# A change to a kernel

A Trainium2 kernel in raw Bass. Each change is traced through the code before it is run; then its result is given, and at the end why.

## The inputs

The reference program's inputs, by name, type and shape:

~~~text
x: float32 [16, 128, 128]
fside_Bx1x1024x16_0: float32 [16, 1, 128, 16]
cond_1024: float32 [16, 128]
L0_cond_W: float32 [128, 128]
L0_cond_fc_bias: float32 [128]
L0_ffn_W1: float32 [512, 128]
L0_ffn_b1: float32 [512]
L0_ffn_W2: float32 [128, 512]
L0_ffn_b2: float32 [128]
L1_cond_Wxz: float32 [128, 128]
L1_cond_bxz: float32 [128]
L1_cond_Whz: float32 [128, 128]
L1_cond_bhz: float32 [128]
L1_cond_Wxr: float32 [128, 128]
L1_cond_bxr: float32 [128]
L1_cond_Whr: float32 [128, 128]
L1_cond_bhr: float32 [128]
L1_cond_Wxh: float32 [128, 128]
L1_cond_bxh: float32 [128]
L1_cond_Whh: float32 [128, 128]
L1_cond_bhh: float32 [128]
L1_cond_Whq: float32 [128, 128]
L1_cond_bhq: float32 [128]
L1_ffn_router_w: float32 [32, 128]
L1_ffn_router_b: float32 [32]
L1_ffn_weights1: float32 [32, 128, 32]
L1_ffn_bias1: float32 [32, 32]
L1_ffn_weights2: float32 [32, 32, 128]
L1_ffn_bias2: float32 [32, 128]
~~~

## The kernel

This version passes the check below. Parts that the changes do not touch are left out, as marked.

~~~python
from contextlib import ExitStack
import numpy as np
import concourse.bass as bass
from concourse import mybir
F32 = mybir.dt.float32
BF16 = mybir.dt.bfloat16
F16 = mybir.dt.float16
U32 = mybir.dt.uint32
ALU = mybir.AluOpType
ACT = mybir.ActivationFunctionType
AX = mybir.AxisListType
B, T, C = 16, 128, 128
R = 16
FF = 4 * C
NF = FF // C
E, HE = 32, 32
NE = E * HE // 128
STEPS = 16
K = T // STEPS
N = STEPS * B
EPS = 1e-5
EXPERT_STEPS = dict(logits=2, best=3, choice=4, penalties=5, turn=6, hidden=7)
LAST_STEPS = dict(logits=2, best=2, choice=3, penalties=3, turn=4, hidden=5)
PRE_GROUPS = [range(0, 4), range(4, 8), range(8, 12), range(12, 14), range(14, 16)]
LOW_RANK_SCALE = 1.0 / (C * R)
KEEP_WARM = 6
OFF = 1e30
V_FC, V_COND, V_B1, V_B2, V_BHQ, V_E1 = 0, 1, 1 + B, 1 + B + NF, 2 + B + NF, 3 + B + NF
NV = V_E1 + NE
WXR, WXZ, WXH, WHR, WHZ, WHH, WHQ = range(7)
GATES = 3
def cols(k, n=N):
    return slice(k * n, (k + 1) * n) if isinstance(k, int) else bass.ds(k * n, n)
def build(nc, xT, vT, early, vectors, ffn, gru, gate_bias, consts, expand, router,
          w1, w2, bias1, bias2, outT):
    ctx = ExitStack()
    with ctx:
        def sb(name, shape, dt=F32):
            return ctx.enter_context(nc.sbuf_tensor(name, shape, dt))
        def bank(name):
            return ctx.enter_context(nc.psum_tensor(name, [128, 512], F32))
        def sem(name):
            return ctx.enter_context(nc.semaphore(name))
# ... lines 44 to 47 left out
        ffn_sb = sb("ffn_sb", [128, 2, FF])
        gru_sb = sb("gru_sb", [128, 7, C])
        gb_sb = sb("gb_sb", [3, 2, GATES, C])
        const_sb = sb("const_sb", [128, 128 + 96 + 3])
        expand_sb = sb("expand_sb", [E, NE * 128])
# ... lines 53 to 60 left out
        g = sb("g", [128, T * B])
        g_hi = sb("g_hi", [128, T * B], F16)
        g_lo = sb("g_lo", [128, T * B], F16)
        ones = sb("ones", [128, 128])
        ones3 = sb("ones3", [3, N], BF16)
        asum = sb("asum", [128, 2])
        gam = sb("gam", [128, 2])
        thr = sb("thr", [128, 2])
        nthr = sb("nthr", [128, 2])
        below = sb("below", [128, 2, FF], F16)
        wq16 = sb("wq16", [128, 2, FF], F16)
        wq = sb("wq", [128, 2, FF])
        gsum = sb("gsum", [3, GATES * C])
        gres = sb("gres", [3, 2, GATES * C])
        gpart = sb("gpart", [3, 2, GATES * C], BF16)
        gpick = sb("gpick", [3, 4, GATES * C], BF16)
        gbias3 = sb("gbias3", [3, GATES * C], BF16)
        gru_hi = sb("gru_hi", [128, WHQ, C], F16)
        gru_lo = sb("gru_lo", [128, WHQ, C], F16)
        w1_hi = sb("w1_hi", [128, NE * 128], F16)
        w1_lo = sb("w1_lo", [128, NE * 128], F16)
        w2_hi = sb("w2_hi", [128, NE, C], F16)
        w2_lo = sb("w2_lo", [128, NE, C], F16)
        router_hi = sb("router_hi", [128, E], F16)
        router_lo = sb("router_lo", [128, E], F16)
        ident = sb("ident", [128, 128], BF16)
        expand_off = sb("expand_off", [E + 3, NE * 128], BF16)
        b1res = sb("b1res", [1, 2, NE * 128])
        b1part = sb("b1part", [1, 3, NE * 128], BF16)
        b2res = sb("b2res", [96, 2, C])
        b2part = sb("b2part", [96, 3, C], BF16)
        b2pick = sb("b2pick", [96, 2, C], BF16)
        bias2_3 = sb("bias2_3", [96, C], BF16)
        x1 = sb("x1", [128, T * B])
        x1_hi = sb("x1_hi", [128, N], F16)
        x1_lo = sb("x1_lo", [128, N], F16)
        hid = sb("hid", [128, 2, N])
        hid_hi = sb("hid_hi", [128, 4, N], F16)
        hid_lo = sb("hid_lo", [128, 4, N], F16)
        hist = sb("hist", [128, 2, N])
        y_sb = sb("y_sb", [128, N])
        y_hi = sb("y_hi", [128, N], F16)
        y_lo = sb("y_lo", [128, N], F16)
        lg = sb("lg", [128, 2, E])
        top = sb("top", [128, 2, 8])
# ... lines 106 to 110 left out
        y_last = sb("y_last", [128, 2, 128])
        y_last_hi = sb("y_last_hi", [128, 2, 128], F16)
        y_last_lo = sb("y_last_lo", [128, 2, 128], F16)
        lg_last = sb("lg_last", [128, 2, E])
        top_last = sb("top_last", [128, 2, 8])
        idx_last = sb("idx_last", [128, 2, 8], U32)
        pen_last = sb("pen_last", [128, 2, 96], BF16)
        penT_last = sb("penT_last", [E + 3, 2, 128], BF16)
        maskT_last = sb("maskT_last", [96, 2, 128], BF16)
        hid_last_hi = sb("hid_last_hi", [128, 2, NE, 128], F16)
        hid_last_lo = sb("hid_last_lo", [128, 2, NE, 128], F16)
        r_sb = sb("r_sb", [128, 2, B])
        z_sb = sb("z_sb", [128, 2, B])
        cand = sb("cand", [128, 2, B])
        keep = sb("keep", [128, 2, B])
        rh = sb("rh", [128, 2, B])
        zh = sb("zh", [128, 2, B])
        m = sb("m", [128, 2, B])
        rh_p = sb("rh_p", [128, 2, 2, B], F16)
        zh_p = sb("zh_p", [128, 2, 2, B], F16)
        m_p = sb("m_p", [128, 2, 2, B], F16)
        R_bank = [bank("R0"), bank("R1")]
        ZH_bank = [bank("ZH0"), bank("ZH1")]
        F_bank = [bank("F0"), bank("F1")]
        O_bank = bank("O")
        L_bank = bank("L")
        vv_bank = [F_bank[0], F_bank[1], R_bank[0], R_bank[1]]
        pre_bank = [ZH_bank[0], ZH_bank[1], O_bank, L_bank, R_bank[0]]
        maskT_ps = L_bank[:, 320:320 + N // 2].bitcast(BF16)
        last_hid_bank = [R_bank[0], ZH_bank[0], F_bank[0], F_bank[1]]
        last_out_bank = [R_bank[1], ZH_bank[1]]
        x_in = [sem(f"x_in{i}") for i in range(4)]
        v_first_in = sem("v_first_in")
        v_in, early_in, vec_in, ffn_in, gru_in = (sem(n) for n in
            ("v_in", "early_in", "vec_in", "ffn_in", "gru_in"))
        gb_in, const_in, expand_in, router_in, w1_in, w2_in, b2_in = (sem(n) for n in
            ("gb_in", "const_in", "expand_in", "router_in", "w1_in", "w2_in", "b2_in"))
        ones_set = sem("ones_set")
        vv_mm, weff_made, pre_mm, pre_made, g_made = (sem(n) for n in
            ("vv_mm", "weff_made", "pre_mm", "pre_made", "g_made"))
        bias_made, asum_made, gamma_mm, thr_step, below_made, wq_made = (sem(n) for n in
            ("bias_made", "asum_made", "gamma_mm", "thr_step", "below_made", "wq_made"))
        gb_step, b2_step, ident_made, expand_made = (sem(n) for n in
            ("gb_step", "b2_step", "ident_made", "expand_made"))
        ffn_hid_mm, ffn_relu, ffn_out_mm, x1_made = (sem(n) for n in
            ("ffn_hid_mm", "ffn_relu", "ffn_out_mm", "x1_made"))
        proj_mm = sem("proj_mm")
        whq_mm, y2_made, logit_mm, logits_made, top_made, idx_made, pen_made = (sem(n) for n in
            ("whq_mm", "y2_made", "logit_mm", "logits_made", "top_made", "idx_made", "pen_made"))
        turn_mm, masks_made, exp_hid_mm, exp_relu, exp_out_mm, res_made, out_sent = (sem(n) for n in
            ("turn_mm", "masks_made", "exp_hid_mm", "exp_relu", "exp_out_mm", "res_made", "out_sent"))
        r_mm, z_mm, cand_mm = sem("r_mm"), sem("z_mm"), sem("cand_mm")
        r_made, z_made, cand_made = sem("r_made"), sem("z_made"), sem("cand_made")
        keep_made, h_made = sem("keep_made"), sem("h_made")
        rh_full, zh_full, m_full = sem("rh_full"), sem("zh_full"), sem("m_full")
        rh_hi, zh_hi, m_hi = sem("rh_hi"), sem("zh_hi"), sem("m_hi")
        rh_lo, zh_lo, m_lo = sem("rh_lo"), sem("zh_lo"), sem("m_lo")
        gru_hi_made, gru_lo_made = sem("gru_hi_made"), sem("gru_lo_made")
        wq16_made, ffn0_out = sem("wq16_made"), sem("ffn0_out")
        w1_hi_made, w2_hi_made, router_hi_made, w_lo_made = (sem(n) for n in
            ("w1_hi_made", "w2_hi_made", "router_hi_made", "w_lo_made"))
        g_hi_made, g_lo_made, x1_hi_made, x1_lo_made = (sem(n) for n in
            ("g_hi_made", "g_lo_made", "x1_hi_made", "x1_lo_made"))
        ffn_hi, ffn_lo, exp_hi, exp_lo, y_hi_made, y_lo_made = (sem(n) for n in
            ("ffn_hi", "ffn_lo", "exp_hi", "exp_lo", "y_hi_made", "y_lo_made"))
        b1_in, b1_step, b1_rows, b1_ones = (sem(n) for n in ("b1_in", "b1_step", "b1_rows", "b1_ones"))
        last_y_mm, last_y, last_y_hi, last_y_lo, last_logit_mm, last_logits, last_top, last_idx = (
            sem("last_" + n) for n in ("y_mm", "y", "y_hi", "y_lo", "logit_mm", "logits", "top", "idx"))
        last_pen, last_turn_mm, last_masks, last_hid_mm, last_hi, last_lo, last_out_mm, last_res, last_sent = (
            sem("last_" + n) for n in ("pen", "turn_mm", "masks", "hid_mm", "hi", "lo", "out_mm", "res", "sent"))
        block = ctx.enter_context(nc.Block())
        def hist_col(par, t):
            if t < 0:
                par, t = 1 - par, STEPS - 1
            return hist[:, par, t * B:(t + 1) * B]
        @block.sync
        def _(sp):
# ... lines 188 to 195 left out
            def store(f, par):
                sp.wait_ge(res_made, f + 1)
                sp.dma_start(outT[:, cols(f)], res[:, par, :]).then_inc(out_sent, 16)
                sp.wait_ge(out_sent, 16 * f + 48)
# ... lines 200 to 211 left out
        def _(pool):
# ... lines 213 to 216 left out
            def g_low(n):
                pool.wait_ge(g_hi_made, n)
                nc.gpsimd.tensor_tensor(g_lo[:, cols(n)], g[:, cols(n)], g_hi[:, cols(n)],
                                        ALU.subtract).then_inc(g_lo_made, 1)
            def x1_low(n):
                pool.wait_ge(x1_hi_made, n)
                nc.gpsimd.tensor_tensor(x1_lo[:], x1[:, cols(n)], x1_hi[:], ALU.subtract).then_inc(x1_lo_made, 1)
            def ffn_low(n, j):
                pool.wait_ge(ffn_hi, (n - 1) * NF + j + 1)
                nc.gpsimd.tensor_tensor(hid_lo[:, j, :], hid[:, j % 2, :], hid_hi[:, j, :],
                                        ALU.subtract).then_inc(ffn_lo, 1)
            def expert_low(q, c):
                pool.wait_ge(exp_hi, q * NE + c + 1)
                nc.gpsimd.tensor_tensor(hid_lo[:, c % 4, :], hid[:, c % 2, :], hid_hi[:, c % 4, :],
                                        ALU.subtract).then_inc(exp_lo, 1)
            pool.wait_ge(gb_in, 16)
            pool.wait_ge(const_in, 16)
# ... lines 234 to 239 left out
            pool.wait_ge(gb_step, 2)
            t_t(gres[:, 0, :], gsum[:], gpart[:, 0, :], ALU.subtract).then_inc(gb_step, 1)
            pool.wait_ge(gb_step, 3)
            t_s(gpart[:, 1, :], gres[:, 0, :], 0.0, None, ALU.add).then_inc(gb_step, 1)
            pool.wait_ge(gb_step, 4)
            t_t(gres[:, 1, :], gres[:, 0, :], gpart[:, 1, :], ALU.subtract).then_inc(gb_step, 1)
            t_s(gpick[:, 0, :], gpart[:, 0, :], pick[0:3, 0:1], None, ALU.mult).then_inc(gb_step, 1)
            t_s(gpick[:, 1, :], gpart[:, 1, :], pick[0:3, 1:2], None, ALU.mult).then_inc(gb_step, 1)
            pool.wait_ge(gb_step, 7)
            t_s(gpick[:, 2, :], gres[:, 1, :], pick[0:3, 2:3], None, ALU.mult).then_inc(gb_step, 1)
            t_t(gpick[:, 3, :], gpick[:, 0, :], gpick[:, 1, :], ALU.add).then_inc(gb_step, 1)
            pool.wait_ge(gb_step, 9)
            t_t(gbias3[:], gpick[:, 2, :], gpick[:, 3, :], ALU.add).then_inc(gb_step, 1)
            g_low(1)
            def chunk(k, first, experts, ffn, more_g):
                if ffn:
                    for j in range(NF):
# ... lines 257 to 260 left out
                if first:
                    for hi_made, full, hi, lo in ((w1_hi_made, w1_sb[:], w1_hi[:], w1_lo[:]),
                                                  (w2_hi_made, w2_sb[:], w2_hi[:], w2_lo[:]),
                                                  (router_hi_made, router_sb[:, 0, :], router_hi[:], router_lo[:])):
                        pool.wait_ge(hi_made, 1 if hi_made is router_hi_made else 2)
                        nc.gpsimd.tensor_tensor(lo, full, hi, ALU.subtract).then_inc(w_lo_made, 1)
                if experts:
                    for c in range(NE):
# ... lines 269 to 279 left out
        def _(act):
            act.dma_start(wt_sb[:], early).then_inc(early_in, 16)
            act.dma_start(vec[:], vectors).then_inc(vec_in, 16)
            act.dma_start(ffn_sb[:], ffn).then_inc(ffn_in, 16)
            act.dma_start(gru_sb[:], gru).then_inc(gru_in, 16)
            act.dma_start(expand_sb[:], expand).then_inc(expand_in, 16)
            act.dma_start(w1_sb[:], w1).then_inc(w1_in, 16)
            def ffn_hidden_relu(n, j):
                act.wait_ge(ffn_hid_mm, n * NF + j + 1)
                if j >= 2:
                    if isinstance(n, int) and n == 0:
                        act.wait_ge(ffn0_out, j - 1)
                    else:
                        act.wait_ge(ffn_lo, (n - 1) * NF + j - 1)
                nc.scalar.activation(hid[:, j % 2, :], F_bank[j % 2][:, 0:N], ACT.Relu,
                                     bias=vec[:, V_B1 + j:V_B1 + j + 1]).then_inc(ffn_relu, 1)
            def ffn_hidden_high(n, j):
                nc.scalar.activation(hid_hi[:, j, :], F_bank[j % 2][:, 0:N], ACT.Relu,
                                     bias=vec[:, V_B1 + j:V_B1 + j + 1]).then_inc(ffn_hi, 1)
            def y_evacuate(q):
                act.wait_ge(whq_mm, q + 1)
                nc.scalar.activation(y_sb[:], L_bank[:, 0:N], ACT.Identity,
                                     bias=vec[:, V_BHQ:V_BHQ + 1]).then_inc(y2_made, 1)
            def expert_relu(q, c):
                act.wait_ge(exp_hid_mm, q * NE + c + 1)
                if c >= 2:
                    act.wait_ge(exp_lo, q * NE + c - 1)
                nc.scalar.activation(hid[:, c % 2, :], F_bank[c % 2][:, 0:N], ACT.Relu,
                                     bias=vec[:, V_E1 + c:V_E1 + c + 1]).then_inc(exp_relu, 1)
            def last_y_evacuate(h):
                act.wait_ge(last_y_mm, h + 1)
                nc.scalar.activation(y_last[:, h, :], L_bank[:, 0:128], ACT.Identity,
                                     bias=vec[:, V_BHQ:V_BHQ + 1]).then_inc(last_y, 1)
            def last_relu(h, c):
                act.wait_ge(last_hid_mm, h * NE + c + 2)
                nc.scalar.activation(hid_last_hi[:, h, c:c + 2, :],
                                     last_hid_bank[c // 2][:, 0:256].rearrange("p (c n) -> p c n", c=2),
                                     ACT.Relu).then_inc(last_hi, 1)
# ... lines 318 to 323 left out
            def gru_chunk(k, par, experts, ffn, last=False):
                at = LAST_STEPS if last else EXPERT_STEPS
                for t in range(STEPS):
                    p = t % 2
                    act.wait_ge(r_mm, k * STEPS + t + 1)
                    nc.scalar.activation(r_sb[:, p, :], R_bank[par][:, t * B:(t + 1) * B],
                                         ACT.Sigmoid).then_inc(r_made, 1)
                    act.wait_ge(z_mm, k * STEPS + t + 1)
                    nc.scalar.activation(z_sb[:, p, :], ZH_bank[par][:, t * B:(t + 1) * B],
                                         ACT.Sigmoid).then_inc(z_made, 1)
                    if experts and t == 1:
                        y_evacuate(k - 1)
                    if last and t == 9:
                        last_y_evacuate(0)
                    act.wait_ge(cand_mm, k * STEPS + t + 1)
                    nc.scalar.activation(cand[:, p, :], ZH_bank[par][:, N + t * B:N + (t + 1) * B],
                                         ACT.Tanh).then_inc(cand_made, 1)
# ... lines 341 to 359 left out
        def _(dve):
            def x1_evacuate(n):
                if isinstance(n, int) and n == 0:
                    dve.wait_ge(ffn0_out, NF)
                else:
                    dve.wait_ge(ffn_out_mm, n)
                nc.vector.scalar_tensor_tensor(
                    out=x1[:, cols(n)].rearrange("p (t b) -> p t b", b=B),
                    in0=O_bank[:, 0:N].rearrange("p (t b) -> p t b", b=B),
                    scalar=vec[:, V_B2:V_B2 + 1],
                    in1=x_sb[:, :, cols(n, STEPS)].rearrange("p b t -> p t b"),
                    op0=ALU.add, op1=ALU.add).then_inc(x1_made, 1)
            def logits(q):
                dve.wait_ge(logit_mm, q + 1)
                nc.vector.tensor_tensor(
                    lg[:], L_bank[:, N:N + 2 * E].rearrange("p (i e) -> p i e", i=2),
                    router_sb[:, 1:2, :].broadcast_to([128, 2, E]), ALU.add).then_inc(logits_made, 1)
            def best_logit(q):
                for i in range(2):
                    nc.vector.max(top[:, i, :], lg[:, i, :]).then_inc(top_made, 1)
            def best_expert(q):
                for i in range(2):
                    nc.vector.max_index(idx[:, i, :], top[:, i, :], lg[:, i, :]).then_inc(idx_made, 1)
            def penalties(q):
                dve.wait_ge(idx_made, 2 * q + 2)
                for i in range(2):
                    nc.vector.tensor_scalar(pen[:, i, :], const_sb[:, 128:224], idx[:, i, 0:1], 1.0,
                                            ALU.is_equal, ALU.subtract).then_inc(pen_made, 1)
            def masks(q):
                dve.wait_ge(turn_mm, q + 1)
                nc.vector.tensor_copy(penT[:], maskT_ps[0:E, :]).then_inc(masks_made, 1)
                nc.vector.tensor_scalar(maskT[:], maskT_ps[0:96, :], 1.0, None, ALU.add).then_inc(masks_made, 1)
            def finish(f, par):
                dve.wait_ge(exp_out_mm, f * NE + NE)
                dve.wait_ge(out_sent, 16 * f + 16)
                nc.vector.scalar_tensor_tensor(out=res[:, par, :], in0=O_bank[:, 0:N], scalar=0.0,
                                               in1=x1[:, cols(f)], op0=ALU.max,
                                               op1=ALU.add).then_inc(res_made, 1)
            def g_high(n):
                nc.vector.tensor_scalar(g_hi[:, cols(n)], g[:, cols(n)], 1.0, None, ALU.mult).then_inc(g_hi_made, 1)
            def x1_high(n):
                dve.wait_ge(x1_made, n + 1)
                nc.vector.tensor_scalar(x1_hi[:], x1[:, cols(n)], 1.0, None, ALU.mult).then_inc(x1_hi_made, 1)
            def y_high(q):
                dve.wait_ge(y2_made, q + 1)
                nc.vector.tensor_copy(y_hi[:], y_sb[:]).then_inc(y_hi_made, 1)
            def y_low(q):
                dve.wait_ge(y_hi_made, q + 1)
                nc.vector.tensor_tensor(y_lo[:], y_sb[:], y_hi[:], ALU.subtract).then_inc(y_lo_made, 1)
            def expert_high(q, c):
                dve.wait_ge(exp_relu, q * NE + c + 1)
                if c >= 4:
                    dve.wait_ge(exp_out_mm, q * NE + c - 3)
                nc.vector.tensor_copy(hid_hi[:, c % 4, :], hid[:, c % 2, :]).then_inc(exp_hi, 1)
            def last_y_high(h):
                dve.wait_ge(last_y, h + 1)
                nc.vector.tensor_copy(y_last_hi[:, h, :], y_last[:, h, :]).then_inc(last_y_hi, 1)
            def last_y_low(h):
                dve.wait_ge(last_y_hi, h + 1)
                nc.vector.tensor_tensor(y_last_lo[:, h, :], y_last[:, h, :], y_last_hi[:, h, :],
                                        ALU.subtract).then_inc(last_y_lo, 1)
            def last_best_logit(h):
                dve.wait_ge(last_logit_mm, h + 1)
                nc.vector.tensor_tensor(lg_last[:, h, :], L_bank[:, N:N + E], router_sb[:, 1, :],
                                        ALU.add).then_inc(last_logits, 1)
                dve.wait_ge(last_logits, h + 1)
                nc.vector.max(top_last[:, h, :], lg_last[:, h, :]).then_inc(last_top, 1)
            def last_best_expert(h):
                dve.wait_ge(last_top, h + 1)
                nc.vector.max_index(idx_last[:, h, :], top_last[:, h, :], lg_last[:, h, :]).then_inc(last_idx, 1)
            def last_penalties(h):
                dve.wait_ge(last_idx, h + 1)
                nc.vector.tensor_scalar(pen_last[:, h, :], const_sb[:, 128:224], idx_last[:, h, 0:1], 1.0,
                                        ALU.is_equal, ALU.subtract).then_inc(last_pen, 1)
            def make_last_masks(h):
                dve.wait_ge(last_turn_mm, h + 1)
                nc.vector.tensor_copy(penT_last[0:E, h, :], maskT_ps[0:E, 0:128]).then_inc(last_masks, 1)
                nc.vector.tensor_scalar(maskT_last[:, h, :], maskT_ps[0:96, 0:128], 1.0, None,
                                        ALU.add).then_inc(last_masks, 1)
            def last_low(h, c):
                dve.wait_ge(last_hi, (h * NE + c) // 2 + 1)
                nc.vector.scalar_tensor_tensor(
                    out=hid_last_lo[:, h, c:c + 2, :],
                    in0=last_hid_bank[c // 2][:, 0:256].rearrange("p (c n) -> p c n", c=2), scalar=0.0,
                    in1=hid_last_hi[:, h, c:c + 2, :], op0=ALU.max, op1=ALU.subtract).then_inc(last_lo, 1)
            def last_finish(h):
                dve.wait_ge(last_out_mm, h + 1)
                if h == 0:
                    dve.wait_ge(out_sent, K * 16)
                half = slice(h * 128, (h + 1) * 128)
                nc.vector.scalar_tensor_tensor(
                    out=res[:, (K - 1) % 2, half], in0=last_out_bank[h][:, 0:128], scalar=0.0,
                    in1=x1[:, (K - 1) * N + h * 128:(K - 1) * N + (h + 1) * 128],
                    op0=ALU.max, op1=ALU.add).then_inc(last_res, 1)
            nc.vector.memset(res[:], 0.0).then_inc(out_sent, 32)
            dve.wait_ge(vec_in, 16)
            nc.vector.tensor_scalar(seq_bias[:], vec[:, V_COND:V_COND + B], vec[:, V_FC:V_FC + 1], None,
                                    ALU.add).then_inc(bias_made, 1)
            h0 = vec[:, V_COND:V_COND + B]
            nc.vector.tensor_copy(hist[:, 1, (STEPS - 1) * B:N], h0).then_inc(h_made, 1)
            nc.vector.tensor_copy(m_p[:, 0, 0, :], h0).then_inc(m_hi, 1)
            dve.wait_ge(m_hi, 1)
            nc.vector.tensor_tensor(m_p[:, 0, 1, :], h0, m_p[:, 0, 0, :], ALU.subtract).then_inc(m_lo, 1)
            def effective_weights(i):
                dve.wait_ge(vv_mm, i + 1)
                nc.vector.scalar_tensor_tensor(
                    out=weff[:, 4 * i:4 * i + 4, :],
                    in0=vv_bank[i][:].rearrange("p (b c) -> p b c", b=4), scalar=LOW_RANK_SCALE,
                    in1=wt_sb[:].rearrange("p (o c) -> p o c", o=1).broadcast_to([128, 4, C]),
                    op0=ALU.mult, op1=ALU.add).then_inc(weff_made, 1)
            def pre_activations(i):
                dve.wait_ge(pre_mm, i + 1)
                if i >= 3:
                    dve.wait_ge(g_made, i - 2)
                seqs, n = PRE_GROUPS[i], len(PRE_GROUPS[i])
                nc.vector.tensor_tensor(
                    pre[:, i % 3, 0:n, :], pre_bank[i][:, 0:n * T].rearrange("p (b t) -> p b t", b=n),
                    seq_bias[:, seqs.start:seqs.stop].rearrange("p (b o) -> p b o", o=1).broadcast_to([128, n, T]),
                    ALU.add).then_inc(pre_made, 1)
            def below_threshold(w):
                nc.vector.tensor_scalar(below[:, w, :], ffn_sb[:, w, :], nthr[:, w:w + 1], None,
                                        ALU.is_lt).then_inc(below_made, 1)
            def ternary(w):
                dve.wait_ge(below_made, w + 1)
                nc.vector.scalar_tensor_tensor(out=wq[:, w, :], in0=ffn_sb[:, w, :], scalar=thr[:, w:w + 1],
                                               in1=below[:, w, :], op0=ALU.is_gt,
                                               op1=ALU.subtract).then_inc(wq_made, 1)
            dve.wait_ge(early_in, 16)
            effective_weights(0)
# ... lines 489 to 495 left out
            nc.vector.tensor_scalar(gam[:], F_bank[0][:, 0:2], 1.0 / (FF * C), EPS,
                                    ALU.mult, ALU.add).then_inc(thr_step, 1)
            dve.wait_ge(thr_step, 1)
            nc.vector.tensor_scalar(thr[:], gam[:], 0.5, None, ALU.mult).then_inc(thr_step, 1)
            nc.vector.tensor_scalar(nthr[:], gam[:], -0.5, None, ALU.mult).then_inc(thr_step, 1)
            dve.wait_ge(thr_step, 3)
            dve.wait_ge(bias_made, 1)
            below_threshold(0)
            below_threshold(1)
            pre_activations(0)
            ternary(0)
            for i in range(1, len(PRE_GROUPS)):
                pre_activations(i)
            ternary(1)
            dve.wait_ge(wq_made, 2)
            nc.vector.tensor_copy(wq16[:], wq[:]).then_inc(wq16_made, 1)
            dve.wait_ge(gru_in, 16)
            nc.vector.tensor_copy(gru_hi[:], gru_sb[:, 0:WHQ, :]).then_inc(gru_hi_made, 1)
            dve.wait_ge(gru_hi_made, 1)
            nc.vector.tensor_tensor(gru_lo[:], gru_sb[:, 0:WHQ, :], gru_hi[:], ALU.subtract).then_inc(gru_lo_made, 1)
            dve.wait_ge(g_made, len(PRE_GROUPS))
            g_high(1)
            x1_evacuate(0)
            def router_constants(t):
                if t == 1:
                    nc.vector.tensor_copy(ident[:], const_sb[:, 0:128]).then_inc(ident_made, 1)
                if t in (2, 3):
                    dve.wait_ge(expand_in, 16)
                    half = slice((t - 2) * 512, (t - 1) * 512)
                    nc.vector.tensor_scalar(expand_off[0:E, half], expand_sb[:, half], OFF, None,
                                            ALU.mult).then_inc(expand_made, 1)
                if t in (5, 7):
                    dve.wait_ge(w1_in, 16)
# ... lines 529 to 540 left out
                if t == 7:
                    dve.wait_ge(b2_step, 1)
                    nc.vector.tensor_tensor(b2res[:, 0, :], b2_sb[:], b2part[:, 0, :], ALU.subtract).then_inc(b2_step, 1)
                if t == 10:
                    dve.wait_ge(b2_step, 2)
                    nc.vector.tensor_copy(b2part[:, 1, :], b2res[:, 0, :]).then_inc(b2_step, 1)
                if t == 11:
                    dve.wait_ge(b2_step, 3)
                    nc.vector.tensor_tensor(b2res[:, 1, :], b2res[:, 0, :], b2part[:, 1, :], ALU.subtract).then_inc(b2_step, 1)
                if t == 13:
                    dve.wait_ge(b2_step, 4)
# ... lines 552 to 557 left out
            def bias1_parts(quarter, i):
                at = cols(quarter)
                if i == 0:
                    dve.wait_ge(b1_in, 16)
                else:
                    dve.wait_ge(b1_step, 5 * quarter + i)
                parts, rest = b1part[:, :, at], b1res[:, :, at]
                if i == 0:
                    ins = nc.vector.tensor_copy(parts[:, 0, :], b1_sb[:, at])
                if i == 1:
                    ins = nc.vector.tensor_tensor(rest[:, 0, :], b1_sb[:, at], parts[:, 0, :], ALU.subtract)
                if i == 2:
                    ins = nc.vector.tensor_copy(parts[:, 1, :], rest[:, 0, :])
                if i == 3:
                    ins = nc.vector.tensor_tensor(rest[:, 1, :], rest[:, 0, :], parts[:, 1, :], ALU.subtract)
                if i == 4:
                    ins = nc.vector.tensor_copy(parts[:, 2, :], rest[:, 1, :])
                ins.then_inc(b1_step, 1)
            def gru_chunk(k, par, first, experts, ffn, fin, more_g, last=False):
                at = LAST_STEPS if last else EXPERT_STEPS
                for t in range(STEPS):
                    p, q = t % 2, (t + 1) % 2
                    h_old, h_new = hist_col(par, t - 1), hist_col(par, t)
                    step = k * STEPS + t
                    dve.wait_ge(h_made, step + 1)
                    dve.wait_ge(r_made, step + 1)
                    nc.vector.tensor_tensor(rh_p[:, p, 0, :], r_sb[:, p, :], h_old, ALU.mult).then_inc(rh_hi, 1)
                    nc.vector.tensor_tensor(rh[:, p, :], r_sb[:, p, :], h_old, ALU.mult).then_inc(rh_full, 1)
                    dve.wait_ge(rh_full, step + 1)
                    nc.vector.tensor_tensor(rh_p[:, p, 1, :], rh[:, p, :], rh_p[:, p, 0, :],
                                            ALU.subtract).then_inc(rh_lo, 1)
                    dve.wait_ge(z_made, step + 1)
                    nc.vector.tensor_tensor(zh_p[:, q, 0, :], z_sb[:, p, :], h_old, ALU.mult).then_inc(zh_hi, 1)
                    nc.vector.tensor_tensor(zh[:, q, :], z_sb[:, p, :], h_old, ALU.mult).then_inc(zh_full, 1)
                    if experts and t == at["choice"]:
                        dve.wait_ge(top_made, 2 * k)
                    nc.vector.tensor_scalar(keep[:, p, :], z_sb[:, p, :], -1.0, 1.0,
                                            ALU.mult, ALU.add).then_inc(keep_made, 1)
                    dve.wait_ge(zh_full, step + 1)
                    nc.vector.tensor_tensor(zh_p[:, q, 1, :], zh[:, q, :], zh_p[:, q, 0, :],
                                            ALU.subtract).then_inc(zh_lo, 1)
                    if experts and t == 1:
                        y_high(k - 1)
                    if experts and t == at["choice"]:
                        best_expert(k - 1)
                    if last and t == 9:
                        last_y_high(0)
                    if ffn and t == 5:
                        x1_high(k + 1)
                    dve.wait_ge(keep_made, step + 1)
                    dve.wait_ge(cand_made, step + 1)
                    nc.vector.tensor_tensor(m_p[:, q, 0, :], keep[:, p, :], cand[:, p, :], ALU.mult).then_inc(m_hi, 1)
                    nc.vector.tensor_tensor(m[:, q, :], keep[:, p, :], cand[:, p, :], ALU.mult).then_inc(m_full, 1)
                    dve.wait_ge(m_full, step + 1)
                    nc.vector.tensor_tensor(m_p[:, q, 1, :], m[:, q, :], m_p[:, q, 0, :],
                                            ALU.subtract).then_inc(m_lo, 1)
                    if experts and t == at["best"] and not last:
                        dve.wait_ge(logits_made, k)
                    nc.vector.tensor_tensor(h_new, zh[:, q, :], m[:, q, :], ALU.add).then_inc(h_made, 1)
                    if fin and t == 0:
                        finish(k - 2, par)
                    if experts and t == at["logits"]:
                        logits(k - 1)
                    if last and t == at["best"]:
                        dve.wait_ge(logits_made, k)
                    if ffn and t == 4:
                        x1_evacuate(k + 1)
                    if last and t == 12:
                        make_last_masks(0)
                    if experts:
                        if t == 1:
# ... lines 629 to 637 left out
                    if more_g and t == 9:
                        g_high(k + 2)
                    if first:
                        router_constants(t)
                    if fin and more_g and 10 <= t < 15:
# ... lines 643 to 674 left out
        def _(pe):
            mm = nc.tensor.matmul
            def three(out, w_hi, w_lo, a_hi, a_lo, stop, wait_lo=None, start=False):
                mm(out, w_lo, a_hi, start=start, stop=False)
                mm(out, w_hi, a_hi, start=False, stop=False)
                if wait_lo:
                    pe.wait_ge(*wait_lo)
                return mm(out, w_hi, a_lo, start=False, stop=stop)
            def ffn_hidden(n, j):
                if j >= 2:
                    pe.wait_ge(ffn_relu, n * NF + j - 1)
                w = wq16[:, 0, j * 128:(j + 1) * 128]
                mm(F_bank[j % 2][:, 0:N], w, g_hi[:, cols(n)], start=True, stop=False)
                mm(F_bank[j % 2][:, 0:N], w, g_lo[:, cols(n)], start=False, stop=True).then_inc(ffn_hid_mm, 1)
            def ffn_out(n, j):
                w = wq16[:, 1, j * 128:(j + 1) * 128]
                pe.wait_ge(ffn_hi, (n - 1) * NF + j + 1)
                mm(O_bank[:, 0:N], w, hid_hi[:, j, :], start=(j == 0), stop=False)
                pe.wait_ge(ffn_lo, (n - 1) * NF + j + 1)
                i = mm(O_bank[:, 0:N], w, hid_lo[:, j, :], start=False, stop=(j == NF - 1))
                if j == NF - 1:
                    i.then_inc(ffn_out_mm, 1)
            def projection(par, gate):
                return [R_bank[par][:, 0:N], ZH_bank[par][:, 0:N], ZH_bank[par][:, N:2 * N]][gate]
            def project_bias(par, gate):
                mm(projection(par, gate), gbias3[:, gate * C:(gate + 1) * C], ones3[:], start=(gate < 2), stop=False,
                   skip_group_check=True)
            def project_first(gate):
                mm(projection(0, gate), gru_sb[:, WXR + gate, :], x1[:, cols(0)], start=False, stop=False,
                   skip_group_check=True)
            def project_high(n, par, gate):
                if gate == 0:
                    pe.wait_ge(x1_hi_made, n)
                mm(projection(par, gate), gru_lo[:, WXR + gate, :], x1_hi[:], start=False, stop=False,
                   skip_group_check=True)
                mm(projection(par, gate), gru_hi[:, WXR + gate, :], x1_hi[:], start=False, stop=False,
                   skip_group_check=True)
            def project_low(n, par, gate):
                if gate == 0:
                    pe.wait_ge(x1_lo_made, n)
                mm(projection(par, gate), gru_hi[:, WXR + gate, :], x1_lo[:], start=False, stop=False,
                   skip_group_check=True)
            def whq(q, par, half):
                at = slice(half * (N // 2), (half + 1) * (N // 2))
                i = mm(L_bank[:, at], gru_sb[:, WHQ, :], hist[:, par, at], start=True, stop=True)
                if half == 1:
                    i.then_inc(whq_mm, 1)
            def router_logits(q):
                pe.wait_ge(y_lo_made, q + 1)
                for i in range(2):
                    out, tok = L_bank[:, N + i * E:N + (i + 1) * E], slice(i * 128, (i + 1) * 128)
                    mm(out, y_lo[:, tok], router_hi[:], start=True, stop=False)
                    mm(out, y_hi[:, tok], router_hi[:], start=False, stop=False)
                    ins = mm(out, y_hi[:, tok], router_lo[:], start=False, stop=True)
                ins.then_inc(logit_mm, 1)
            def turn_masks(q):
                pe.wait_ge(pen_made, 2 * q + 2)
                for i in range(2):
                    ins = nc.tensor.transpose(maskT_ps[0:96, i * 128:(i + 1) * 128], pen[:, i, :], ident[:])
                ins.then_inc(turn_mm, 1)
            def expert_hidden(q, c):
                if c >= 2:
                    pe.wait_ge(exp_relu, q * NE + c - 1)
                block_c = slice(c * 128, (c + 1) * 128)
                three(F_bank[c % 2][:, 0:N], w1_hi[:, block_c], w1_lo[:, block_c], y_hi[:], y_lo[:], False, start=True)
                if c == 0:
                    pe.wait_ge(masks_made, 2 * q + 1)
                mm(F_bank[c % 2][:, 0:N], expand_off[0:E, block_c], penT[:], start=False,
                   stop=True).then_inc(exp_hid_mm, 1)
            def expert_bias2(q):
                pe.wait_ge(masks_made, 2 * q + 2)
                mm(O_bank[:, 0:N], bias2_3[:], maskT[:], start=True, stop=False)
            def expert_out(q, c):
                pe.wait_ge(exp_hi, q * NE + c + 1)
                three(O_bank[:, 0:N], w2_hi[:, c, :], w2_lo[:, c, :], hid_hi[:, c % 4, :], hid_lo[:, c % 4, :],
                      c == NE - 1, (exp_lo, q * NE + c + 1)).then_inc(exp_out_mm, 1)
            def last_whq(h):
                mm(L_bank[:, 0:128], gru_sb[:, WHQ, :], hist[:, (K - 1) % 2, h * 128:(h + 1) * 128],
                   start=True, stop=True).then_inc(last_y_mm, 1)
            def last_router_logits(h):
                pe.wait_ge(last_y_lo, h + 1)
                out = L_bank[:, N:N + E]
                mm(out, y_last_lo[:, h, :], router_hi[:], start=True, stop=False)
                mm(out, y_last_hi[:, h, :], router_hi[:], start=False, stop=False)
                mm(out, y_last_hi[:, h, :], router_lo[:], start=False, stop=True).then_inc(last_logit_mm, 1)
            def last_turn_masks(h):
                pe.wait_ge(last_pen, h + 1)
                nc.tensor.transpose(maskT_ps[0:96, 0:128], pen_last[:, h, :], ident[:]).then_inc(last_turn_mm, 1)
            def last_hidden(h, c):
                if h == 1 and c % 2 == 0:
                    pe.wait_ge(last_lo, c // 2 + 1)
                out = last_hid_bank[c // 2][:, (c % 2) * 128:(c % 2 + 1) * 128]
                block_c = slice(c * 128, (c + 1) * 128)
                three(out, w1_hi[:, block_c], w1_lo[:, block_c], y_last_hi[:, h, :], y_last_lo[:, h, :],
                      False, start=True)
                if c == 0:
                    pe.wait_ge(last_masks, 2 * h + 2)
                mm(out, expand_off[:, block_c], penT_last[:, h, :], start=False, stop=True).then_inc(last_hid_mm, 1)
            def last_out(h, c):
                out = last_out_bank[h][:, 0:128]
                if c == 0:
                    mm(out, bias2_3[:], maskT_last[:, h, :], start=True, stop=False)
                if c % 2 == 0:
                    pe.wait_ge(last_lo, (h * NE + c) // 2 + 1)
                ins = three(out, w2_hi[:, c, :], w2_lo[:, c, :], hid_last_hi[:, h, c, :],
                            hid_last_lo[:, h, c, :], c == NE - 1)
                if c == NE - 1:
                    ins.then_inc(last_out_mm, 1)
            def product(out, gate, part, low=False):
                if not low:
                    mm(out, gru_lo[:, WHR + gate, :], part, start=False, stop=False, skip_group_check=True)
                return mm(out, gru_hi[:, WHR + gate, :], part, start=False, stop=low, skip_group_check=True)
            def low_rank(i):
                for b in range(4 * i, 4 * i + 4):
                    ins = mm(vv_bank[i][:, (b % 4) * C:(b % 4 + 1) * C], v_sb[:, b, :], v_sb[:, b, :],
                             start=True, stop=True)
                ins.then_inc(vv_mm, 1)
            def pre_product(i):
                seqs = PRE_GROUPS[i]
                pe.wait_ge(weff_made, seqs.start // 4 + 1)
                pe.wait_ge(x_in[seqs.start // 4], 16)
                for j, b in enumerate(seqs):
                    ins = mm(pre_bank[i][:, j * T:(j + 1) * T], weff[:, b, :], x_sb[:, b, :],
                             start=True, stop=True)
                ins.then_inc(pre_mm, 1)
# ... lines 800 to 814 left out
            def first_hidden(j):
                if j >= 2:
                    pe.wait_ge(ffn_relu, j - 1)
                mm(F_bank[j % 2][:, 0:N], wq[:, 0, j * 128:(j + 1) * 128], g[:, cols(0)],
                   start=True, stop=True).then_inc(ffn_hid_mm, 1)
            def first_out(j):
                pe.wait_ge(ffn_relu, j + 1)
                mm(O_bank[:, 0:N], wq[:, 1, j * 128:(j + 1) * 128], hid[:, j % 2, :],
                   start=(j == 0), stop=(j == NF - 1)).then_inc(ffn0_out, 1)
# ... lines 824 to 831 left out
            pe.wait_ge(gb_step, 10)
            for gate in range(GATES):
                project_bias(0, gate)
            pe.wait_ge(x1_made, 1)
            project_first(0)
            pe.wait_ge(gru_lo_made, 1)
            pe.wait_ge(wq16_made, 1)
            def gru_chunk(k, par, first, experts, ffn, fin, last=False):
                when = LAST_STEPS if last else EXPERT_STEPS
                for t in range(STEPS):
                    q = t % 2
                    step = k * STEPS + t
                    at = slice(t * B, (t + 1) * B)
                    r_out, z_out = R_bank[par][:, at], ZH_bank[par][:, at]
                    if ffn and t == 0:
                        pe.wait_ge(g_lo_made, k + 1)
                    if not (first and t == 0):
                        pe.wait_ge(zh_lo, step)
                        product(r_out, 0, zh_p[:, q, 0, :])
                        product(r_out, 0, zh_p[:, q, 1, :], low=True)
                    pe.wait_ge(m_hi, step + 1)
                    product(r_out, 0, m_p[:, q, 0, :])
                    if not (first and t == 0):
                        product(z_out, 1, zh_p[:, q, 0, :])
                        product(z_out, 1, zh_p[:, q, 1, :], low=True)
                        product(z_out, 1, m_p[:, q, 0, :])
                    pe.wait_ge(m_lo, step + 1)
                    product(r_out, 0, m_p[:, q, 1, :], low=True).then_inc(r_mm, 1)
                    if first and t == 0:
                        project_first(1)
                        project_first(2)
                        product(z_out, 1, m_p[:, q, 0, :])
                    product(z_out, 1, m_p[:, q, 1, :], low=True).then_inc(z_mm, 1)
                    if ffn and t < NF:
                        ffn_hidden(k + 1, t)
                    if experts and t == 0:
                        whq(k - 1, 1 - par, 0)
                    if fin and t == 1:
                        pe.wait_ge(res_made, k - 1)
                    if ffn and t == 4:
                        for gate in range(GATES):
                            project_bias(1 - par, gate)
                    if ffn and t == 6:
                        project_high(k + 1, 1 - par, 0)
                    if experts and t == when["turn"]:
                        turn_masks(k - 1)
                    if experts and when["hidden"] <= t < when["hidden"] + NE:
                        expert_hidden(k - 1, t - when["hidden"])
                    if ffn and t == 15:
                        project_high(k + 1, 1 - par, 2)
                        project_low(k + 1, 1 - par, 2)
                    if last and t == 10:
                        last_router_logits(0)
                    if last and 13 <= t:
                        last_hidden(0, 2 * (t - 13))
                        last_hidden(0, 2 * (t - 13) + 1)
                    pe.wait_ge(z_made, step + 1)
                    pe.wait_ge(rh_hi, step + 1)
                    c_out = ZH_bank[par][:, N + t * B:N + (t + 1) * B]
                    product(c_out, 2, rh_p[:, q, 0, :])
                    pe.wait_ge(rh_lo, step + 1)
                    product(c_out, 2, rh_p[:, q, 1, :], low=True).then_inc(cand_mm, 1)
                    if experts and t == 0:
                        whq(k - 1, 1 - par, 1)
                    if experts and t == when["logits"]:
                        router_logits(k - 1)
                    if ffn and 1 <= t < 1 + NF:
                        ffn_out(k + 1, t - 1)
                    if ffn and t == 6:
                        project_low(k + 1, 1 - par, 0)
                        project_high(k + 1, 1 - par, 1)
                    if ffn and t == 7:
                        project_low(k + 1, 1 - par, 1)
                    if experts and t == when["hidden"]:
                        expert_bias2(k - 1)
                    if last and t == 12:
                        last_turn_masks(0)
                    out_block = t - when["hidden"] - (2 if last and t > 8 else 1)
                    if experts and 0 <= out_block < NE and not (last and t == 8):
                        expert_out(k - 1, out_block)
                    if last and t == 15:
# ... lines 913 to 941 left out
def kernel(x, fside_Bx1x1024x16_0, cond_1024, L0_cond_W, L0_cond_fc_bias, L0_ffn_W1, L0_ffn_b1,
# ... lines 943 to 952 left out
    arrays = {
# ... lines 954 to 962 left out
        "consts": np.concatenate([np.eye(128, dtype=f32), np.tile(np.arange(E, dtype=f32), (128, 3)),
# ... lines 964 to 973 left out
    args = [nc.dram_tensor(n, v.shape, mybir.dt.from_np(v.dtype), kind="ExternalInput").ap()
            for n, v in arrays.items()]
    out = nc.dram_tensor("outT", (C, T * B), F32, kind="ExternalOutput").ap()
    build(nc, *args, out)
    r = run_bass_kernel_spmd(nc, [arrays], core_ids=[0])
    return np.ascontiguousarray(a(r.results[0]["outT"]).reshape(C, T, B).transpose(2, 1, 0))
~~~

## The check

Each version is built for the chip and then run in the instruction-level simulator with its race detector on. The run must end, and the outputs must be finite and agree with the reference within bounds. A version can fail by a data race, a semaphore race, a deadlock, NaN or inf, wrong values, a read of memory that it has not written, or a refusal by the build. The simulator fills memory that was never written with NaN and refuses most reads of bytes that still belong to an earlier tile.

## Change 1, to the kernel above

~~~diff
--- before.py
+++ after.py
@@ -126,9 +126,7 @@
         rh = sb("rh", [128, 2, B])
         zh = sb("zh", [128, 2, B])
         m = sb("m", [128, 2, B])
-        rh_p = sb("rh_p", [128, 2, 2, B], F16)
         zh_p = sb("zh_p", [128, 2, 2, B], F16)
-        m_p = sb("m_p", [128, 2, 2, B], F16)
         R_bank = [bank("R0"), bank("R1")]
         ZH_bank = [bank("ZH0"), bank("ZH1")]
         F_bank = [bank("F0"), bank("F1")]
@@ -163,8 +161,7 @@
         r_made, z_made, cand_made = sem("r_made"), sem("z_made"), sem("cand_made")
         keep_made, h_made = sem("keep_made"), sem("h_made")
         rh_full, zh_full, m_full = sem("rh_full"), sem("zh_full"), sem("m_full")
-        rh_hi, zh_hi, m_hi = sem("rh_hi"), sem("zh_hi"), sem("m_hi")
-        rh_lo, zh_lo, m_lo = sem("rh_lo"), sem("zh_lo"), sem("m_lo")
+        zh_hi, zh_lo = sem("zh_hi"), sem("zh_lo")
         gru_hi_made, gru_lo_made = sem("gru_hi_made"), sem("gru_lo_made")
         wq16_made, ffn0_out = sem("wq16_made"), sem("ffn0_out")
         w1_hi_made, w2_hi_made, router_hi_made, w_lo_made = (sem(n) for n in
@@ -457,9 +454,7 @@
                                     ALU.add).then_inc(bias_made, 1)
             h0 = vec[:, V_COND:V_COND + B]
             nc.vector.tensor_copy(hist[:, 1, (STEPS - 1) * B:N], h0).then_inc(h_made, 1)
-            nc.vector.tensor_copy(m_p[:, 0, 0, :], h0).then_inc(m_hi, 1)
-            dve.wait_ge(m_hi, 1)
-            nc.vector.tensor_tensor(m_p[:, 0, 1, :], h0, m_p[:, 0, 0, :], ALU.subtract).then_inc(m_lo, 1)
+            nc.vector.tensor_copy(m[:, 0, :], h0).then_inc(m_full, 1)
             def effective_weights(i):
                 dve.wait_ge(vv_mm, i + 1)
                 nc.vector.scalar_tensor_tensor(
@@ -581,11 +576,7 @@
                     step = k * STEPS + t
                     dve.wait_ge(h_made, step + 1)
                     dve.wait_ge(r_made, step + 1)
-                    nc.vector.tensor_tensor(rh_p[:, p, 0, :], r_sb[:, p, :], h_old, ALU.mult).then_inc(rh_hi, 1)
                     nc.vector.tensor_tensor(rh[:, p, :], r_sb[:, p, :], h_old, ALU.mult).then_inc(rh_full, 1)
-                    dve.wait_ge(rh_full, step + 1)
-                    nc.vector.tensor_tensor(rh_p[:, p, 1, :], rh[:, p, :], rh_p[:, p, 0, :],
-                                            ALU.subtract).then_inc(rh_lo, 1)
                     dve.wait_ge(z_made, step + 1)
                     nc.vector.tensor_tensor(zh_p[:, q, 0, :], z_sb[:, p, :], h_old, ALU.mult).then_inc(zh_hi, 1)
                     nc.vector.tensor_tensor(zh[:, q, :], z_sb[:, p, :], h_old, ALU.mult).then_inc(zh_full, 1)
@@ -606,13 +597,10 @@
                         x1_high(k + 1)
                     dve.wait_ge(keep_made, step + 1)
                     dve.wait_ge(cand_made, step + 1)
-                    nc.vector.tensor_tensor(m_p[:, q, 0, :], keep[:, p, :], cand[:, p, :], ALU.mult).then_inc(m_hi, 1)
                     nc.vector.tensor_tensor(m[:, q, :], keep[:, p, :], cand[:, p, :], ALU.mult).then_inc(m_full, 1)
-                    dve.wait_ge(m_full, step + 1)
-                    nc.vector.tensor_tensor(m_p[:, q, 1, :], m[:, q, :], m_p[:, q, 0, :],
-                                            ALU.subtract).then_inc(m_lo, 1)
                     if experts and t == at["best"] and not last:
                         dve.wait_ge(logits_made, k)
+                    dve.wait_ge(m_full, step + 2)
                     nc.vector.tensor_tensor(h_new, zh[:, q, :], m[:, q, :], ALU.add).then_inc(h_made, 1)
                     if fin and t == 0:
                         finish(k - 2, par)
@@ -784,6 +772,8 @@
                 if not low:
                     mm(out, gru_lo[:, WHR + gate, :], part, start=False, stop=False, skip_group_check=True)
                 return mm(out, gru_hi[:, WHR + gate, :], part, start=False, stop=low, skip_group_check=True)
+            def whole(out, gate, part):
+                return mm(out, gru_sb[:, WHR + gate, :], part, start=False, stop=True, skip_group_check=True)
             def low_rank(i):
                 for b in range(4 * i, 4 * i + 4):
                     ins = mm(vv_bank[i][:, (b % 4) * C:(b % 4 + 1) * C], v_sb[:, b, :], v_sb[:, b, :],
@@ -849,19 +839,15 @@
                         pe.wait_ge(zh_lo, step)
                         product(r_out, 0, zh_p[:, q, 0, :])
                         product(r_out, 0, zh_p[:, q, 1, :], low=True)
-                    pe.wait_ge(m_hi, step + 1)
-                    product(r_out, 0, m_p[:, q, 0, :])
-                    if not (first and t == 0):
-                        product(z_out, 1, zh_p[:, q, 0, :])
-                        product(z_out, 1, zh_p[:, q, 1, :], low=True)
-                        product(z_out, 1, m_p[:, q, 0, :])
-                    pe.wait_ge(m_lo, step + 1)
-                    product(r_out, 0, m_p[:, q, 1, :], low=True).then_inc(r_mm, 1)
+                    pe.wait_ge(m_full, step + 1)
+                    whole(r_out, 0, m[:, q, :]).then_inc(r_mm, 1)
                     if first and t == 0:
                         project_first(1)
                         project_first(2)
-                        product(z_out, 1, m_p[:, q, 0, :])
-                    product(z_out, 1, m_p[:, q, 1, :], low=True).then_inc(z_mm, 1)
+                    else:
+                        product(z_out, 1, zh_p[:, q, 0, :])
+                        product(z_out, 1, zh_p[:, q, 1, :], low=True)
+                    whole(z_out, 1, m[:, q, :]).then_inc(z_mm, 1)
                     if ffn and t < NF:
                         ffn_hidden(k + 1, t)
                     if experts and t == 0:
@@ -886,11 +872,9 @@
                         last_hidden(0, 2 * (t - 13))
                         last_hidden(0, 2 * (t - 13) + 1)
                     pe.wait_ge(z_made, step + 1)
-                    pe.wait_ge(rh_hi, step + 1)
+                    pe.wait_ge(rh_full, step + 1)
                     c_out = ZH_bank[par][:, N + t * B:N + (t + 1) * B]
-                    product(c_out, 2, rh_p[:, q, 0, :])
-                    pe.wait_ge(rh_lo, step + 1)
-                    product(c_out, 2, rh_p[:, q, 1, :], low=True).then_inc(cand_mm, 1)
+                    whole(c_out, 2, rh[:, q, :]).then_inc(cand_mm, 1)
                     if experts and t == 0:
                         whq(k - 1, 1 - par, 1)
                     if experts and t == when["logits"]:
~~~

### Trace

1. The hunks, in order.
- Buffers: `rh_p` and `m_p` (fp16 high and low halves) go; `rh`, `m`, `zh_p` stay.
- Semaphores: `rh_hi`, `rh_lo`, `m_hi`, `m_lo` go; `zh_hi`, `zh_lo` stay.
- Prologue of DVE: three instructions on `m_p` become one copy of `h0` into `m[:, 0, :]`, which increments `m_full`.
- DVE step, r part: the `rh_p` products and the wait on `rh_full` go.
- DVE step, m part: the `m_p` products go; the wait becomes `m_full >= step + 2`, placed just before `h_new`.
- PE: new helper `whole`, one fp32 matmul with `gru_sb`.
- PE step, r and z: `m_p` products become `whole` on `m[:, q, :]`; the z products with `zh_p` move behind `r_mm`.
- PE step, candidate: one `whole` on `rh[:, q, :]` after `rh_full`.

2. Counting `m_full`. The prologue brings it to 1. DVE step 0 writes `m[:, 1, :]` and brings it to 2; step s brings it to s+2. DVE waits `m_full, step + 2`: 2 at step 0, 66 at step 64, 129 at step 127. Each is exactly its own increment. PE waits `m_full, step + 1`: 1 at step 0 (the `h0` copy), 2 at step 1, 65 at step 64, 128 at step 127 (DVE step 126). The old DVE wait of step+1 would have been one short after the extra increment, and the diff shifts it. All printed increments come from DVE, in its order, so no other increment can satisfy a wait early.

3. Do slots agree? DVE at step t writes `m[:, q, :]` with q = (t+1)%2. PE at step t+1 uses q = (t+1)%2. Step 0: DVE writes slot 1, PE reads slot 1 in step 1; PE in step 0 reads slot 0, written by the prologue copy. That copy follows `dve.wait_ge(vec_in, 16)`. For `rh`, DVE writes slot p = t%2 and PE reads q = t%2 in the same step after `rh_full >= step + 1`. At step 0 that is 1, at step 127 it is 128, one increment per step. Both agree.

4. Can `m` be overwritten under a reader? DVE step t writes slot (t+1)%2, last read by PE in step t-1, in the matmuls up to `z_mm`. Before that write DVE has passed `dve.wait_ge(r_made, step + 1)`; ACT waited `r_mm >= step + 1`, and that matmul of step t comes behind all of step t-1. The Trainium skill's TensorE page states that matmuls start and complete in program order, so the read has ended. The DVE reader of the same slot, `h_new` of step t-2, ended before `h_made` reached t, below the wait `h_made >= t+1`. Step 1 overwriting `h0` in slot 0 is covered likewise by `r_made >= 2`.

5. Can `rh` be overwritten, now that PE reads it and DVE no longer waits on it? Step t writes slot t%2, last read by PE in the candidate matmul of step t-2. DVE passed `cand_made >= t-1` in step t-2 before its m product, hence before this write. The earlier DVE write of that slot completed before PE passed `rh_full`, which precedes that same `cand_mm`. The removed wait therefore carried nothing else: its only consumer on DVE was the `rh_p` low subtraction, which is gone.

6. Does DVE have a same-engine read too early? `h_new` reads `zh[:, q, :]` after `zh_full >= step + 1` and `m[:, q, :]` after `m_full >= step + 2`. `m` itself reads `keep` and `cand` after `keep_made` and `cand_made`. `rh` reads `h_old` after `h_made` and `r_sb` after `r_made`. No RAW is left to DVE's pipeline alone.

7. ACT buffers: `r_sb[:, p, :]` of step t overwrites what DVE read at step t-2. ACT waits `r_mm >= t+1`, whose PE instruction waited for `m_full >= t+1`, from DVE step t-1, behind the rh product of t-2 whose completion PE saw through `rh_full`. `z_sb` readers of t-2 raised `zh_hi`, `zh_full` and `keep_made`; DVE waited for the last two in that step, and the `zh_hi` one comes before the `zh_full` one on DVE. `cand` of t-2 was read by the m product raising `m_full` to t, below the awaited count. These stay ordered.

8. The moved z products. In step t they read `zh_p[:, t%2]`, after the same step's `pe.wait_ge(zh_lo, step)`. `zh_lo` follows `zh_full`, which follows the high write on DVE. DVE writes that slot next in step t+1, behind `z_made >= t+2`, so behind the PE reads of step t. In the first step both the old and new code skip `zh_p`, and the else branch skips only there.

9. PSUM banks. After `r_mm`, ACT may read `R_bank[par]` while PE writes z products, but those go to `ZH_bank[par]`, another bank. Could ACT still be reading `ZH_bank` for the candidate of step t-1? PE passed `m_full >= t+1`, which DVE raises only after `cand_made >= t`; ACT has finished. The candidate matmul waits `z_made >= step + 1` before writing that bank. The next write of `R_bank` at step t+1 waits `zh_lo >= t+1`, which DVE raises after `r_made >= t+1`. No collision appears.

10. Accumulation. `whole` has `start=False`, so it adds onto `project_bias` and the projections, whose bits are set: gates 0 and 1 start their banks, and gate 2 shares gate 1's bank without a start. In the first step `project_first(1)` and `(2)` still precede `whole(z_out, ...)`. `skip_group_check=True` covers the interleaving and repeated `stop`. The PSUM page of the Trainium skill says the last-flag has no observable effect.

11. Operands of `whole`: `gru_sb[:, WHR + gate, :]` is [128, 128] fp32 and `m[:, q, :]` [128, 16] fp32, both in SBUF, matching dtypes, like `project_first`, output 16 fp32 columns in one bank. Gates 0, 1, 2 select WHR, WHZ, WHH. Is `gru_sb` loaded? PE passes `gru_lo_made >= 1` before the chunks; DVE raised it after `gru_in >= 16`.

12. Values: hi plus lo products dropped the lo-by-lo term; full fp32 products keep it. The z, r and candidate sums are algebraically unchanged, with W·zh + W·m for z and r, and W·rh for the candidate.

13. Indirect users of the removed waits. `whq(..., 0)` at t = 0 reads history steps 0 to 7: `m_full` from DVE step 15 of the chunk lies behind `h_made` waits covering them. `whq(..., 1)` reads steps 8 to 15: PE has passed `rh_full >= step + 1`, and that product followed `h_made >= step + 1`. The logits wait only moved ahead of the m_full wait. Left-out parts, including the tail after step 15 and any reuse of removed names, are not judged.

14. Weighing: no printed line leaves a fault. The riskiest new access is PE reading single fp32 `m`, which DVE rewrites two steps later; `dve.wait_ge(r_made, step + 1)` closes it, and `m_full, step + 2` closes the read in `h_new`. A pass is forecast, with the unseen lines as the residual risk.

Verdict before the run: it passes the check (chance of passing: 92 in 100).

### Result

The version passed the check. It also gave the right result on a Trainium2 chip.

## Why change 1 passed

A near version failed with a data race:

~~~text
PsumBankConflict: PSUM bank conflict (core 0): Activation READ(ZH0) and the earlier PE WRITE(ZH0) both use PSUM bank 2, partitions 0-31, and nothing orders them: the earlier instruction is PE instruction #60 and engine Activation is only synchronized with PE instructions through #58.
Prior Instruction I-3223 :  PE Matmult out=[dt.float32@ZH0_set+16:[[512, 128], [1, 16]]] in=[dt.float32@zh_set+16:[[32, 128], [1, 16]], dt.float32@gru_sb_set+512:[[896, 128], [1, 128]]] start_tensor_calc=False stop_tensor_calc=False tile_size=(128, 128) tile_position=(0, 0) 
[cut]
~~~

From that version to this one (the hunks that bear on the fault; 9 others are left out):

~~~diff
--- before.py
+++ after.py
@@ -828,13 +837,16 @@
                         pe.wait_ge(g_lo_made, k + 1)
                     if not (first and t == 0):
-                        pe.wait_ge(zh_full, step)
-                        product(r_out, 0, zh[:, q, :])
-                        product(z_out, 1, zh[:, q, :])
+                        pe.wait_ge(zh_lo, step)
+                        product(r_out, 0, zh_p[:, q, 0, :])
+                        product(r_out, 0, zh_p[:, q, 1, :], low=True)
                     pe.wait_ge(m_full, step + 1)
-                    product(r_out, 0, m[:, q, :], True).then_inc(r_mm, 1)
+                    whole(r_out, 0, m[:, q, :]).then_inc(r_mm, 1)
                     if first and t == 0:
                         project_first(1)
                         project_first(2)
-                    product(z_out, 1, m[:, q, :], True).then_inc(z_mm, 1)
+                    else:
+                        product(z_out, 1, zh_p[:, q, 0, :])
+                        product(z_out, 1, zh_p[:, q, 1, :], low=True)
+                    whole(z_out, 1, m[:, q, :]).then_inc(z_mm, 1)
                     if ffn and t < NF:
                         ffn_hidden(k + 1, t)
~~~

The place most easily broken is the early recurrent product into the bank that ACT still reads. `ZH_bank[par]` holds both the z columns and, from column `N`, the candidate columns. In step t the z products on `zh_p` now stand after `pe.wait_ge(m_full, step + 1)`. DVE raises `m_full` to that value in step t-1, only after `dve.wait_ge(cand_made, step + 1)`, so ACT's Tanh of step t-1 has finished reading.

The near version issued `product(z_out, 1, zh[:, q, :])` after only `pe.wait_ge(zh_full, step)`, a count DVE raises before it waits for `cand_made`. Its message names PE #60, writing ZH0 from column 16 with `zh` slot 1 and row 4 of `gru_sb` (`WHZ`): step 1. ACT is ordered only through #58, by the printed order the candidate matmul of step 0. The ACT instruction is cut off; it is likely the Tanh of step 0. The columns differ, yet the bank and quadrant are the same. The PSUM page and the message agree that such a pair needs an order.

The r products may stay early: `zh_lo` already follows `r_made`, and they write another bank. The old kernel had the same protection through `m_hi`.

The trace in hindsight. Step 9 decided it: it asked whether ACT could still be reading `ZH_bank` and closed this with `m_full >= t+1` behind `cand_made >= t`, the order the near version lacked. Step 14 ranked `m` as the riskiest access; the near run points at the `ZH` bank instead.

One slip: step 1, "three instructions on `m_p`". Two touch `m_p`; the third is the wait on `m_hi`.

The semaphore counts and slot parities of steps 2 to 8 recount correctly. Step 13 left the unseen tail unjudged; the pass settles that for the simulator, and the reported chip result shows a correct run there.

To carry over. When a recurrent matmul is moved or its wait replaced, check that its wait follows every other engine's last access to the whole PSUM bank and quadrant, including reads of different columns from the previous step.
